# A change to a kernel

A Trainium2 kernel in Tile. Each change is traced through the code before it is run; then its result is given, and at the end why.

## The inputs

From the reference program:

~~~python
kernel_name = 'mk_conv_preact_d2_conv_nhwc32_4b165c'
def setup_inputs(seed: int = 0):
    np.random.seed(seed)
    _w = jnp.asarray
    def _rec_inputs():
        import jax
        import jax.numpy as jnp
        _gk = jax.random.key(seed)
        x = -0.0002928 + 1 * jax.random.normal(jax.random.fold_in(_gk, 1), (16, 256, 32, 32), jnp.float32)
        return x
    x = _rec_inputs()
    def _L0_conv_setup():
        import jax, jax.numpy as jnp
        import numpy as np
        B, C, W, H = (16, 256, 32, 32)
        HEADS = 4
        key = jax.random.key(seed)
        ks = jax.random.split(key, 9)
        d = C // HEADS
        return {'x': jax.random.normal(ks[0], (B, C, W, H), jnp.float32), 'Wq': jax.random.normal(ks[1], (C, C), jnp.float32) * 0.05, 'bq': jax.random.normal(ks[2], (C,), jnp.float32) * 0.05, 'Wk': jax.random.normal(ks[3], (C, C), jnp.float32) * 0.05, 'bk': jax.random.normal(ks[4], (C,), jnp.float32) * 0.05, 'Wv': jax.random.normal(ks[5], (C, C), jnp.float32) * 0.05, 'bv': jax.random.normal(ks[6], (C,), jnp.float32) * 0.05, 'rel_h': jax.random.normal(ks[7], (1, HEADS, d, 1, H), jnp.float32), 'rel_w': jax.random.normal(ks[8], (1, HEADS, d, W, 1), jnp.float32)}
    _L0_conv_all = _L0_conv_setup()
    _L0_conv_in = {k: v for k, v in _L0_conv_all.items() if k in ('Wq', 'bq', 'Wk', 'bk', 'Wv', 'bv', 'rel_h', 'rel_w', )}
    del _L0_conv_all
    def _L1_conv_setup():
        import jax, jax.numpy as jnp
        import numpy as np
        B, C, W, H = (16, 256, 32, 32)
        HEADS = 4
        key = jax.random.key(seed)
        ks = jax.random.split(key, 9)
        d = C // HEADS
        return {'x': jax.random.normal(ks[0], (B, C, W, H), jnp.float32), 'Wq': jax.random.normal(ks[1], (C, C), jnp.float32) * 0.05, 'bq': jax.random.normal(ks[2], (C,), jnp.float32) * 0.05, 'Wk': jax.random.normal(ks[3], (C, C), jnp.float32) * 0.05, 'bk': jax.random.normal(ks[4], (C,), jnp.float32) * 0.05, 'Wv': jax.random.normal(ks[5], (C, C), jnp.float32) * 0.05, 'bv': jax.random.normal(ks[6], (C,), jnp.float32) * 0.05, 'rel_h': jax.random.normal(ks[7], (1, HEADS, d, 1, H), jnp.float32), 'rel_w': jax.random.normal(ks[8], (1, HEADS, d, W, 1), jnp.float32)}
    _L1_conv_all = _L1_conv_setup()
    _L1_conv_in = {k: v for k, v in _L1_conv_all.items() if k in ('Wq', 'bq', 'Wk', 'bk', 'Wv', 'bv', 'rel_h', 'rel_w', )}
    del _L1_conv_all
    return {
        "x": x,
        "L0_conv_Wq": _L0_conv_in["Wq"],
        "L0_conv_bq": _L0_conv_in["bq"],
        "L0_conv_Wk": _L0_conv_in["Wk"],
        "L0_conv_bk": _L0_conv_in["bk"],
        "L0_conv_Wv": _L0_conv_in["Wv"],
        "L0_conv_bv": _L0_conv_in["bv"],
        "L0_conv_rel_h": _L0_conv_in["rel_h"],
        "L0_conv_rel_w": _L0_conv_in["rel_w"],
        "L1_conv_Wq": _L1_conv_in["Wq"],
        "L1_conv_bq": _L1_conv_in["bq"],
        "L1_conv_Wk": _L1_conv_in["Wk"],
        "L1_conv_bk": _L1_conv_in["bk"],
        "L1_conv_Wv": _L1_conv_in["Wv"],
        "L1_conv_bv": _L1_conv_in["bv"],
        "L1_conv_rel_h": _L1_conv_in["rel_h"],
        "L1_conv_rel_w": _L1_conv_in["rel_w"],
    }
~~~

## The kernel

This version passes the check below. Parts that the changes do not touch are left out, as marked.

~~~python
from contextlib import ExitStack
from itertools import chain
import concourse.bass as bass
import concourse.tile as tile
from concourse import mybir
from concourse.masks import make_identity
from concourse._compat import with_exitstack
F32 = mybir.dt.float32
F32R = mybir.dt.float32r
I32 = mybir.dt.int32
AF = mybir.ActivationFunctionType
ALU = mybir.AluOpType
AX = mybir.AxisListType
P = 128
HALF = 512
G = 16
EPS = 1e-5
SHIFT = 36.0
DEN_LO = 1e-22
DEN_HI = 1e24
class Shape:
    def __init__(self, x, layers):
        self.B, self.C, self.W, self.H = x.shape
        self.N = self.W * self.H
        self.NL = len(layers)
        self.HEADS = layers[0]["rel_h"].shape[1]
        self.D = self.C // self.HEADS
        self.CC = self.C // P
        self.NT = self.N // P
        self.NH = self.N // HALF
        self.GT = self.H // G
        self.COUNT = self.C * self.W * self.GT
        assert (self.D, self.CC, self.NT, self.NH, self.NL) == (64, 2, 8, 2, 2)
def flat(ap):
    return ap.rearrange("p w h -> p (w h)")
def rows(t, h):
    return t.rearrange("p c (w h) -> p (c w) h", h=h)
@with_exitstack
def fast_path(ctx, tc, sh, x, out, W, den_all):
    nc = tc.nc
    B, C, H, N, CC, NT, NH, D, GT = (
        sh.B, sh.C, sh.H, sh.N, sh.CC, sh.NT, sh.NH, sh.D, sh.GT
# ... lines 43 to 49 stand in the diff
    small = ctx.enter_context(tc.tile_pool(name="small", bufs=2))
# ... lines 51 to 62 stand in the diff
        for cc in range(CC):
            nc.sync.dma_start(xt[b][:, cc, :], flat(x[b, cc * P : (cc + 1) * P]))
    units = [(b, 0) for b in range(3)]
    for b in range(3, B):
# ... lines 67 to 112 stand in the diff
        nc.gpsimd.tensor_tensor(shift, negs.pop(u), rstd, ALU.mult)
        rss[u] = (rstd, shift)
        xns[u] = gnpool.tile([P, CC, N], F32, tag="gn", name=f"xn_{u}")
    def norm_apply(u, gs):
        rstd, shift = rss[u]
        for g in gs:
            nc.scalar.activation(
                grouped(xns[u], g),
                grouped(xt[units[u][0]], g),
                AF.Identity,
# ... lines 123 to 147 stand in the diff
                    stop=(cc == CC - 1),
# ... lines 149 to 190 stand in the diff
        if g == 0:
            vts[u] = vpool.tile([P, NT, C], F32, tag="v", name=f"v_{u}")
        pv = psum2(f"pv_{u}_{g}").rearrange("p a (b c) -> p (a b) c", c=C)
        for i in range(4):
            t = 4 * g + i
            for cc in range(CC):
                nc.tensor.matmul(
                    pv[:, i, :],
                    xns[u][:, cc, t * P : (t + 1) * P],
                    W.wv[l][:, cc, :],
                    start=(cc == 0 and i % 2 == 0),
                    stop=(cc == CC - 1 and i % 2 == 1),
                    skip_group_check=True,
                )
        def out_of_psum():
            nc.scalar.copy(vts[u][:, 4 * g : 4 * g + 4, :], pv)
        return out_of_psum
# ... lines 208 to 216 stand in the diff
            ab[:, :, H + half * XH : H + (half + 1) * XH]
            .unsqueeze(3)
            .to_broadcast([P, 2, XH, H]),
            ALU.add,
        )
# ... lines 222 to 246 stand in the diff
    def add_up(blk, j):
        u, pr, half = blk
        if j == 0:
            return
        if j == 1:
            accs[blk] = apool.tile([P, 2, HALF], F32, tag="acc", name=f"acc_{u}_{pr}_{half}")
# ... lines 253 to 302 stand in the diff
        xs = xt[b][:, pr, half * HALF : (half + 1) * HALF]
        o = outs.pop(blk)
        nc.vector.tensor_tensor(o, o, rdens.pop(blk), ALU.mult)
        nc.vector.scalar_tensor_tensor(xs, o, W.bv[l][:, pr : pr + 1], xs, ALU.add, ALU.add)
        if l == NL - 1 and half == NH - 1:
            nc.sync.dma_start(flat(out[b, pr * P : (pr + 1) * P]), xt[b][:, pr, :])
    blocks = [(u, pr, half) for u in range(NU) for pr in range(CC) for half in range(NH)]
    for n, blk in enumerate(blocks):
# ... lines 311 to 394 stand in the diff
    nc = tc.nc
    C, H, N, CC, NT, NH, D, GT, HEADS = (
        sh.C, sh.H, sh.N, sh.CC, sh.NT, sh.NH, sh.D, sh.GT, sh.HEADS
    )
    one = ctx.enter_context(tc.tile_pool(name="g_one", bufs=1))
    gn = ctx.enter_context(tc.tile_pool(name="g_gn", bufs=2))
    work = ctx.enter_context(tc.tile_pool(name="g_work", bufs=2))
    pp = ctx.enter_context(tc.tile_pool(name="g_p", bufs=5))
    ps2 = ctx.enter_context(tc.tile_pool(name="g_ps", bufs=2, space=bass.MemoryType.PSUM))
    ps1 = ctx.enter_context(tc.tile_pool(name="g_pt", bufs=2, space=bass.MemoryType.PSUM))
    pso = ctx.enter_context(tc.tile_pool(name="g_po", bufs=2, space=bass.MemoryType.PSUM))
    rel = []
    for l, lw in enumerate(layers):
        rel_l = one.tile([P, CC, N], F32, tag=f"rel{l}", name=f"g_rel{l}")
        for hd in range(HEADS):
            r0, pr = (hd % 2) * D, hd // 2
            rh = work.tile([P, H], F32, tag="rh", name=f"g_rh{l}{hd}")
            rw = work.tile([P, sh.W], F32, tag="rw", name=f"g_rw{l}{hd}")
            nc.sync.dma_start(rh[r0 : r0 + D], lw["rel_h"][0, hd].rearrange("d x y -> d (x y)"))
            nc.sync.dma_start(rw[r0 : r0 + D], lw["rel_w"][0, hd].rearrange("d x y -> d (x y)"))
            nc.vector.tensor_tensor(
                rel_l[r0 : r0 + D, pr, :].rearrange("p (w y) -> p w y", y=H),
                rh[r0 : r0 + D].unsqueeze(1).to_broadcast([D, sh.W, H]),
                rw[r0 : r0 + D].unsqueeze(2).to_broadcast([D, sh.W, H]),
                ALU.add,
            )
        rel.append(rel_l)
    def group_mean(src, name):
        red = work.tile([P, CC, G], F32, tag="red", name=f"g_red{name}")
        for cc in range(CC):
            nc.vector.tensor_reduce(
                red[:, cc, :],
                src[:, cc, :].rearrange("p (w g t) -> p g w t", g=G, t=GT),
                AX.XY,
                ALU.add,
            )
        pm = ps1.tile([P, HALF], F32, tag="t", name=f"g_pm{name}")
        for cc in range(CC):
            nc.tensor.matmul(
                pm[:, :G], W.avg, red[:, cc, :], start=(cc == 0), stop=(cc == CC - 1)
            )
        return pm[:, :G].unsqueeze(2).to_broadcast([P, G, GT])
    def per_column(t):
        return t.unsqueeze(1).to_broadcast([P, CC * sh.W, H])
    def layer(xb, l):
        pm = group_mean(xb, f"m{l}")
        mean = work.tile([P, H], F32, tag="mean", name=f"g_mean{l}")
        nc.vector.tensor_copy(mean.rearrange("p (g t) -> p g t", t=GT), pm)
        xc = gn.tile([P, CC, N], F32, tag="gn", name=f"g_xc{l}")
        nc.gpsimd.tensor_tensor(rows(xc, H), rows(xb, H), per_column(mean), ALU.subtract)
        sq = gn.tile([P, CC, N], F32, tag="gn", name=f"g_sq{l}")
        nc.gpsimd.tensor_tensor(sq, xc, xc, ALU.mult)
        pv = group_mean(sq, f"v{l}")
        var = work.tile([P, H], F32, tag="var", name=f"g_var{l}")
        nc.vector.tensor_scalar(
            var.rearrange("p (g t) -> p g t", t=GT), pv, EPS, None, ALU.add
        )
        rstd = work.tile([P, H], F32, tag="rstd", name=f"g_rstd{l}")
        nc.gpsimd.tensor_tensor(rstd, var, W.mhalf, ALU.pow)
        nc.gpsimd.tensor_tensor(rows(xc, H), rows(xc, H), per_column(rstd), ALU.mult)
        vt = one.tile([P, NT, C], F32, tag="v", name=f"g_v{l}")
        for t in range(NT):
            pt = ps1.tile([P, HALF], F32, tag="t", name=f"g_pv{l}{t}")
            for cc in range(CC):
                nc.tensor.matmul(
                    pt[:, :C],
                    xc[:, cc, t * P : (t + 1) * P],
                    W.wv[l][:, cc, :],
                    start=(cc == 0),
                    stop=(cc == CC - 1),
                )
            nc.scalar.copy(vt[:, t, :], pt[:, :C])
        kq = {}
        for pr in range(CC):
            for which, w, bias in (("k", W.wk, W.bk), ("q", W.wq, W.bq)):
                pk = ps2.tile([P, NH, HALF], F32, tag="s", name=f"g_p{which}{l}{pr}")
                for nh in range(NH):
                    for cc in range(CC):
                        nc.tensor.matmul(
                            pk[:, nh, :],
                            w[l][:, cc, pr * P : (pr + 1) * P],
                            xc[:, cc, nh * HALF : (nh + 1) * HALF],
# ... lines 477 to 479 left out
                t = one.tile([P, N], F32, tag=f"{which}{pr}", name=f"g_{which}{l}{pr}")
                nc.scalar.activation(
                    t.rearrange("p (a n) -> p a n", a=NH),
                    pk,
                    AF.Identity,
                    bias=bias[l][:, pr : pr + 1],
                )
                kq[which, pr] = t
        for hd in range(HEADS):
            for half in range(NH):
                block(xb, l, hd, half, kq, vt)
    def block(xb, l, hd, half, kq, vt):
        r0, pr = (hd % 2) * D, hd // 2
        rs = slice(r0, r0 + D)
        name = f"{l}_{hd}_{half}"
        ps_ = []
        for s in range(HALF // P):
            i0 = half * HALF + s * P
            ps = ps2.tile([P, NH, HALF], F32, tag="s", name=f"g_ps{name}_{s}")
            for nh in range(NH):
                jc = slice(nh * HALF, (nh + 1) * HALF)
                nc.tensor.matmul(
                    ps[:, nh, :], kq["q", pr][rs, i0 : i0 + P], kq["k", pr][rs, jc],
                    start=True, stop=False,
                )
                nc.tensor.matmul(
                    ps[:, nh, :], rel[l][rs, pr, i0 : i0 + P], kq["q", pr][rs, jc],
                    start=False, stop=True,
                )
            nmax = work.tile([P, 1], F32, tag="nmax", name=f"g_nmax{name}_{s}")
            nc.vector.tensor_reduce(nmax, ps, AX.XY, ALU.max, negate=True)
            p = pp.tile([P, N], F32, tag="p", name=f"g_p{name}_{s}")
            den = work.tile([P, 1], F32, tag="den", name=f"g_den{name}_{s}")
            nc.scalar.activation(
                p.rearrange("p (a n) -> p a n", a=NH), ps, AF.Exp, bias=nmax, accum_out=den
            )
            rden = work.tile([P, 1], F32, tag="rden", name=f"g_rden{name}_{s}")
            nc.vector.reciprocal(rden, den)
            nc.vector.tensor_scalar(p, p, rden, None, ALU.mult)
            ps_.append(p)
        po = pso.tile([P, HALF], F32, tag="o", name=f"g_po{name}")
        for j in range(NT):
            pt = ps1.tile([P, HALF], F32, tag="t", name=f"g_pt{name}_{j}")
            for s, p in enumerate(ps_):
                nc.tensor.transpose(
                    pt[:, s * P : (s + 1) * P], p[:, j * P : (j + 1) * P], W.ident
                )
            at = work.tile([P, HALF], F32, tag="at", name=f"g_at{name}_{j}")
            nc.vector.tensor_copy(at, pt)
            nc.tensor.matmul(
                po,
                vt[:, j, pr * P : (pr + 1) * P],
                at,
                start=(j == 0),
                stop=(j == NT - 1),
            )
        xs = xb[rs, pr, half * HALF : (half + 1) * HALF]
        nc.vector.scalar_tensor_tensor(
            xs, po[rs, :], W.bv[l][rs, pr : pr + 1], xs, ALU.add, ALU.add
        )
    with tc.For_i(0, sh.B, 1) as b:
        xb = one.tile([P, CC, N], F32, tag="x", name="g_x")
        for cc in range(CC):
            nc.sync.dma_start(
                xb[:, cc, :],
                x[bass.ds(b, 1), cc * P : (cc + 1) * P].rearrange("o p w h -> p (o w h)"),
            )
        for l in range(sh.NL):
            layer(xb, l)
        for cc in range(CC):
            nc.sync.dma_start(
                out[bass.ds(b, 1), cc * P : (cc + 1) * P].rearrange("o p w h -> p (o w h)"),
                xb[:, cc, :],
            )
class Weights:
    pass
@with_exitstack
def load_weights(ctx, tc, sh, layers, const):
    nc = tc.nc
    C, N, CC, D, HEADS, H = sh.C, sh.N, sh.CC, sh.D, sh.HEADS, sh.H
    stage = ctx.enter_context(tc.tile_pool(name="w_stage", bufs=3))
    psum = ctx.enter_context(tc.tile_pool(name="w_psum", bufs=2, space=bass.MemoryType.PSUM))
    W = Weights()
    W.ident = const.tile([P, P], F32, tag="ident", name="ident")
    make_identity(nc, W.ident)
    W.avg = const.tile([P, P], F32, tag="avg", name="avg")
    nc.vector.memset(W.avg, 1.0 / sh.COUNT)
    W.ones = const.tile([P, P], F32, tag="ones", name="ones")
    nc.vector.memset(W.ones, 1.0)
    W.mhalf = const.tile([P, H], F32, tag="mhalf", name="mhalf")
    nc.vector.memset(W.mhalf, -0.5)
    W.shift = const.tile([P, 1], F32, tag="shift", name="shift")
# ... lines 572 to 585 stand in the diff
            wn = stage.tile([P, CC, C], F32, tag="wn", name=f"wn{li}{name}")
            nc.sync.dma_start(wn, lw[name].rearrange("(oc p) c -> p oc c", p=P))
            w = const.tile([P, CC, C], F32, tag=f"{name}{li}", name=f"{name}{li}")
            pw = psum.tile([P, CC, C], F32, tag="pw", name=f"pw{li}{name}")
            for cc in range(CC):
                for oc in range(CC):
                    nc.tensor.transpose(
                        pw[:, cc, oc * P : (oc + 1) * P],
                        wn[:, oc, cc * P : (cc + 1) * P],
                        W.ident,
                    )
            nc.vector.tensor_copy(w, pw)
            into.append(w)
        for name, into in (("bq", W.bq), ("bk", W.bk), ("bv", W.bv)):
            t = const.tile([P, CC], F32, tag=f"{name}{li}", name=f"{name}{li}")
            nc.sync.dma_start(t, lw[name].rearrange("(cc p) -> p cc", p=P))
            into.append(t)
        rel = const.tile([P, CC, P], F32, tag=f"rel{li}", name=f"rel{li}")
        nc.vector.memset(rel, 0.0)
        for hd in range(HEADS):
            r0, pr = (hd % 2) * D, hd // 2
            nc.sync.dma_start(
                rel[r0 : r0 + D, pr, r0 : r0 + H],
                lw["rel_h"][0, hd].rearrange("d x y -> d (x y)"),
            )
            nc.sync.dma_start(
                rel[r0 : r0 + D, pr, r0 + H : r0 + H + sh.W],
                lw["rel_w"][0, hd].rearrange("d x y -> d (x y)"),
            )
        W.rel.append(rel)
    return W
@with_exitstack
def kernel_body(
    ctx: ExitStack,
    tc: tile.TileContext,
    x: bass.AP,
    layers: list,
    out: bass.AP,
):
    nc = tc.nc
    sh = Shape(x, layers)
    const = ctx.enter_context(tc.tile_pool(name="const", bufs=1))
    nblk = sh.NL * sh.B * sh.CC * sh.NH
    den_all = const.tile([P, nblk, 8], F32, tag="den_all", name="den_all")
    W = load_weights(tc, sh, layers, const)
    with tc.manual_schedule():
        fast_path(tc, sh, x, out, W, den_all)
    with ExitStack() as s:
        pool = s.enter_context(tc.tile_pool(name="chk", bufs=1))
        psum = s.enter_context(
            tc.tile_pool(name="chk_ps", bufs=1, space=bass.MemoryType.PSUM)
        )
        flatden = den_all.rearrange("p n e -> p (n e)")
        low = pool.tile([P, nblk * 8], F32, tag="low", name="low")
        nc.vector.tensor_scalar(low, flatden, DEN_LO, None, ALU.is_ge)
        good = pool.tile([P, nblk * 8], F32, tag="good", name="good")
        nc.vector.scalar_tensor_tensor(good, flatden, DEN_HI, low, ALU.is_le, ALU.mult)
        cnt = pool.tile([P, 1], F32, tag="cnt", name="cnt")
        nc.vector.tensor_reduce(cnt, good, AX.X, ALU.min)
        pc = psum.tile([P, 1], F32, tag="pc", name="pc")
        nc.tensor.matmul(pc[0:1, :], cnt, W.ones[:, 0:1], start=True, stop=True)
        flag = const.tile([1, 1], I32, tag="flag", name="flag")
        nc.vector.tensor_copy(flag, pc[0:1, :])
    ok = nc.values_load(flag[0:1, 0:1], min_val=0, max_val=P)
    with tc.If(ok < P):
        general_path(tc, sh, x, layers, out, W)
_PARTS = ["Wq", "bq", "Wk", "bk", "Wv", "bv", "rel_h", "rel_w"]
def kernel(**inputs):
    import numpy as _np
    import concourse.bacc as _bacc
    import concourse.tile as _tile
    from concourse import mybir as _mybir
    from concourse.bass_utils import run_bass_kernel_spmd as _run
    nc = _bacc.Bacc("TRN2", target_bir_lowering=False, num_devices=1)
    arrays = {}
    def given(name):
        a = _np.ascontiguousarray(inputs[name])
        arrays[f"in_{name}_dram"] = a
        return nc.dram_tensor(
            f"in_{name}_dram", a.shape, _mybir.dt.from_np(a.dtype), kind="ExternalInput"
# ... lines 666 to 673 left out
~~~

## The check

Each version is built for the chip and then run in the instruction-level simulator with its race detector on. The run must end, and the outputs must be finite and agree with the reference within bounds. A version can fail by a data race, a semaphore race, a deadlock, NaN or inf, wrong values, a read of memory that it has not written, or a refusal by the build. The simulator fills memory that was never written with NaN and refuses most reads of bytes that still belong to an earlier tile. Tile gives a tile its slot at its first write; tiles of one tag take their slots in the order in which the code first writes them, while other ready work may be reordered; a deadlock over slots is found when the kernel is built.

## Change 1, to the kernel above

~~~diff
--- before.py
+++ after.py
@@ -43,7 +43,6 @@
     )
     NL = sh.NL
     Q = NT // 2
-    SEEDED = Q - 1
     XH = HALF // H
     xpool = ctx.enter_context(tc.tile_pool(name="xpool", bufs=4))
     gnpool = ctx.enter_context(tc.tile_pool(name="gnpool", bufs=2))
@@ -51,12 +50,12 @@
     kqpool = ctx.enter_context(tc.tile_pool(name="kqpool", bufs=2))
     vpool = ctx.enter_context(tc.tile_pool(name="vpool", bufs=2))
     ppool = ctx.enter_context(tc.tile_pool(name="ppool", bufs=12))
-    apool = ctx.enter_context(tc.tile_pool(name="apool", bufs=2))
+    apool = ctx.enter_context(tc.tile_pool(name="apool", bufs=3))
     fpool = ctx.enter_context(tc.tile_pool(name="fpool", bufs=2))
+    opool = ctx.enter_context(tc.tile_pool(name="opool", bufs=4))
     dpool = ctx.enter_context(tc.tile_pool(name="dpool", bufs=2, space=bass.MemoryType.DRAM))
     ps_s = ctx.enter_context(tc.tile_pool(name="ps_s", bufs=3, space=bass.MemoryType.PSUM))
     ps_o = ctx.enter_context(tc.tile_pool(name="ps_o", bufs=1, space=bass.MemoryType.PSUM))
-    ps_m = ctx.enter_context(tc.tile_pool(name="ps_m", bufs=1, space=bass.MemoryType.PSUM))
     xt = {}
     def load_x(b):
         xt[b] = xpool.tile([P, CC, N], F32, tag="x", name=f"x_{b}")
@@ -67,46 +66,41 @@
         units += [(b - 3, 1), (b, 0)]
     units += [(b, 1) for b in range(B - 3, B)]
     NU = len(units)
-    ks, qs, abt, abh, abl, vts, xns = {}, {}, {}, {}, {}, {}, {}
+    ks, qs, abt, vts, xns = {}, {}, {}, {}, {}
     def psum2(name):
         return ps_s.tile([P, 2, HALF], F32, tag="s", name=name)
+    def psum_out(name):
+        return ps_o.tile([P, 2, HALF], F32, tag="o", name=name)
     reds, negs, sums, rss = {}, {}, {}, {}
     def grouped(t, g):
         return t.rearrange("p c (w g t) -> p g (c w) t", g=G, t=GT)[:, g]
-    def norm_sum(u, cc):
-        if cc == 0:
-            reds[u] = small.tile([P, CC, G], F32, tag="red", name=f"red_{u}")
-        nc.vector.tensor_reduce(
-            reds[u][:, cc, :],
-            xt[units[u][0]][:, cc, :].rearrange("p (w g t) -> p g w t", g=G, t=GT),
-            AX.XY,
-            ALU.add,
+    def of_group(u, g, func, into, **bias):
+        junk = small.tile([P, CC * sh.W, GT], F32, tag="junk", name=f"junk_{u}_{g}")
+        nc.scalar.activation(
+            junk, grouped(xt[units[u][0]], g), func, accum_out=into[:, g : g + 1], **bias
         )
-    def norm_mean(u):
-        red = reds.pop(u)
-        pm = ps_m.tile([P, HALF], F32, tag="m", name=f"pm_{u}")
-        for cc in range(CC):
+    def norm_sums(u, gs):
+        if u not in reds:
+            reds[u] = small.tile([P, G], F32, tag="red", name=f"red_{u}")
+        for g in gs:
+            of_group(u, g, AF.Identity, reds[u])
+    def mean_of_rows(pm, red):
+        for h in range(2):
             nc.tensor.matmul(
-                pm[:, :G], W.avg, red[:, cc, :], start=(cc == 0), stop=(cc == CC - 1)
-            )
+                pm[h * D : (h + 1) * D, :], W.avg[:, :D], red, start=True, stop=True
+            )
+    def norm_mean(u, pm):
+        mean_of_rows(pm, reds.pop(u))
         negs[u] = small.tile([P, G], F32, tag="neg", name=f"neg_{u}")
-        nc.scalar.mul(negs[u], pm[:, :G], -1.0)
+        nc.scalar.mul(negs[u], pm, -1.0)
         sums[u] = small.tile([P, G], F32, tag="sum", name=f"sum_{u}")
     def norm_squares(u, gs):
         for g in gs:
-            junk = small.tile([P, CC * sh.W, GT], F32, tag="junk", name=f"junk_{u}_{g}")
-            nc.scalar.activation(
-                junk,
-                grouped(xt[units[u][0]], g),
-                AF.Square,
-                bias=negs[u][:, g : g + 1],
-                accum_out=sums[u][:, g : g + 1],
-            )
-    def norm_var(u):
-        pm = ps_m.tile([P, HALF], F32, tag="m", name=f"pv_{u}")
-        nc.tensor.matmul(pm[:, :G], W.avg, sums.pop(u), start=True, stop=True)
+            of_group(u, g, AF.Square, sums[u], bias=negs[u][:, g : g + 1])
+    def norm_var(u, pm):
+        mean_of_rows(pm, sums.pop(u))
         var = small.tile([P, G], F32, tag="var", name=f"var_{u}")
-        nc.scalar.activation(var, pm[:, :G], AF.Identity, bias=W.eps)
+        nc.scalar.activation(var, pm, AF.Identity, bias=W.eps)
         rstd = small.tile([P, G], F32, tag="rstd", name=f"rstd_{u}")
         nc.gpsimd.tensor_tensor(rstd, var, W.mhalf[:, :G], ALU.pow)
         shift = small.tile([P, G], F32, tag="nshift", name=f"nshift_{u}")
@@ -123,25 +117,14 @@
                 bias=shift[:, g : g + 1],
                 scale=rstd[:, g : g + 1],
             )
-    class Banks:
-        def __init__(self, name, of_scores):
-            if of_scores:
-                self.both = psum2(name)
-                self.bank = [self.both[:, a, :] for a in range(2)]
-            else:
-                self.both = None
-                self.bank = [
-                    ps_m.tile([P, HALF], F32, tag="m", name=f"{name}_m"),
-                    ps_o.tile([P, HALF], F32, tag="o", name=f"{name}_o"),
-                ]
-    def project(u, pr, which, of_scores):
+    def project(u, pr, which, banks=psum2):
         l = units[u][1]
         w, bias = (W.wk, W.bk) if which == "k" else (W.wq, W.bq)
-        pk = Banks(f"p{which}_{u}_{pr}", of_scores)
+        pk = banks(f"p{which}_{u}_{pr}")
         for nh in range(NH):
             for cc in range(CC):
                 nc.tensor.matmul(
-                    pk.bank[nh],
+                    pk[:, nh, :],
                     w[l][:, cc, pr * P : (pr + 1) * P],
                     xns[u][:, cc, nh * HALF : (nh + 1) * HALF],
                     start=(cc == 0),
@@ -149,42 +132,26 @@
                 )
         def out_of_psum():
             t = kqpool.tile([P, N], F32, tag=which, name=f"{which}_{u}_{pr}")
-            halves = t.rearrange("p (a n) -> p a n", a=NH)
-            b = bias[l][:, pr : pr + 1]
-            if of_scores:
-                nc.scalar.activation(halves, pk.both, AF.Identity, bias=b)
-            else:
-                for nh in range(NH):
-                    nc.scalar.activation(halves[:, nh, :], pk.bank[nh], AF.Identity, bias=b)
+            nc.scalar.activation(
+                t.rearrange("p (a n) -> p a n", a=NH), pk, AF.Identity, bias=bias[l][:, pr : pr + 1]
+            )
             (ks if which == "k" else qs)[u, pr] = t
         return out_of_psum
     def positions(u, pr):
         l = units[u][1]
-        pa = Banks(f"pa_{u}_{pr}", False)
-        q = qs[u, pr]
+        pa = psum2(f"pa_{u}_{pr}").rearrange("p a (e r) -> p (a e) r", r=P)
         for j in range(NT):
-            at, e = divmod(j, Q)
-            o = pa.bank[at][:, e * P : (e + 1) * P]
-            chunk = q[:, j * P : (j + 1) * P]
-            rel = W.rel[l][:, pr, :]
-            a, b = (chunk, rel) if e < SEEDED else (rel, chunk)
-            nc.tensor.matmul(o, a, b, start=True, stop=True)
+            nc.tensor.matmul(
+                pa[:, j, :],
+                qs[u, pr][:, j * P : (j + 1) * P],
+                W.rel[l][:, pr, :],
+                start=(j % Q == 0),
+                stop=(j % Q == Q - 1),
+                skip_group_check=True,
+            )
         def out_of_psum():
-            t = kqpool.tile([P, 2, SEEDED * P], F32, tag="abt", name=f"abt_{u}_{pr}")
-            hi = kqpool.tile([P, 2, P], F32R, tag="hi", name=f"hi_{u}_{pr}")
-            lo = kqpool.tile([P, 2, P], F32R, tag="lo", name=f"lo_{u}_{pr}")
-            for at in range(2):
-                last = pa.bank[at][:, SEEDED * P :]
-                nc.scalar.copy(t[:, at, :], pa.bank[at][:, : SEEDED * P])
-                nc.scalar.copy(hi[:, at, :], last)
-            abt[u, pr], abh[u, pr], abl[u, pr] = t, hi, lo
-            def low_half():
-                for at in range(2):
-                    last = pa.bank[at][:, SEEDED * P :]
-                    nc.vector.tensor_tensor(
-                        lo[:, at, :], last, hi.bitcast(F32)[:, at, :], ALU.subtract
-                    )
-            return low_half
+            abt[u, pr] = kqpool.tile([P, NT, P], F32, tag="abt", name=f"abt_{u}_{pr}")
+            nc.scalar.copy(abt[u, pr], pa)
         return out_of_psum
     def values(u, g):
         l = units[u][1]
@@ -208,9 +175,8 @@
     seeds, probs, accs, outs = {}, {}, {}, {}
     def seed(blk, j):
         u, pr, half = blk
-        ps = psum2(f"ps_{u}_{pr}_{half}_{j}")
-        at, e = divmod(j, Q)
-        ab = abt[u, pr][:, at, e * P : (e + 1) * P].rearrange("p (h r) -> p h r", h=2)
+        ps = (psum_out if j in (Q - 1, Q) else psum2)(f"ps_{u}_{pr}_{half}_{j}")
+        ab = abt[u, pr][:, j, :].rearrange("p (h r) -> p h r", h=2)
         nc.vector.tensor_tensor(
             ps.rearrange("p h (w y) -> p h w y", y=H),
             ab[:, :, :H].unsqueeze(2).to_broadcast([P, 2, XH, H]),
@@ -222,25 +188,17 @@
         seeds[blk, j] = ps
     def scores(blk, j):
         u, pr, half = blk
-        ps = seeds.pop((blk, j), None)
-        seeded = ps is not None
-        if not seeded:
-            ps = psum2(f"ps_{u}_{pr}_{half}_{j}")
-        jc = slice(j * P, (j + 1) * P)
-        ic = slice(half * HALF, (half + 1) * HALF)
-        hs = [slice(0, D), slice(D, P)]
+        ps = seeds.pop((blk, j))
         for h in range(2):
+            hs = slice(h * D, (h + 1) * D)
             nc.tensor.matmul(
-                ps[:, h, :], ks[u, pr][hs[h], jc], qs[u, pr][hs[h], ic],
-                start=not seeded, stop=seeded, skip_group_check=seeded,
-            )
-        if not seeded:
-            for part, last in ((abh, False), (abl, True)):
-                for h in range(2):
-                    nc.tensor.matmul(
-                        ps[:, h, :], part[u, pr][hs[h], j // Q, :], W.pick[hs[h], ic],
-                        start=False, stop=last,
-                    )
+                ps[:, h, :],
+                ks[u, pr][hs, j * P : (j + 1) * P],
+                qs[u, pr][hs, half * HALF : (half + 1) * HALF],
+                start=False,
+                stop=True,
+                skip_group_check=True,
+            )
         p = ppool.tile([P, 2, HALF], F32, tag="p", name=f"p_{u}_{pr}_{half}_{j}")
         nc.scalar.activation(p, ps, AF.Exp, bias=W.shift)
         probs[blk, j] = p
@@ -253,50 +211,58 @@
             nc.vector.tensor_tensor(accs[blk], probs[blk, 0], probs[blk, 1], ALU.add)
         else:
             nc.vector.tensor_tensor(accs[blk], accs[blk], probs[blk, j], ALU.add)
-    pos = {}
-    def attend(blk, js):
+    def attend(blk, po, js):
         u, pr, half = blk
-        if js[0] == 0:
-            pos[blk] = ps_o.tile([P, HALF], F32, tag="o", name=f"po_{u}_{pr}_{half}")
         for j in js:
-            p = probs.pop((blk, j))
+            p = probs[blk, j]
             for h in range(2):
                 c0 = pr * P + h * D
                 nc.tensor.matmul(
-                    pos[blk][h * D : (h + 1) * D, :],
+                    po[h * D : (h + 1) * D, :],
                     vts[u][:, j, c0 : c0 + D],
                     p[:, h, :],
                     start=(j == 0),
                     stop=(j == NT - 1),
                 )
-    def sums_of_p(blk):
+    index, rdens, dens = {}, {}, {}
+    def take_out(blk, po):
         u, pr, half = blk
-        name = f"{u}_{pr}_{half}"
-        pd = ps_m.tile([P, HALF], F32, tag="m", name=f"pd_{name}")
-        acc = accs.pop(blk)
-        for h in range(2):
-            nc.tensor.matmul(
-                pd[h * D : (h + 1) * D, :], W.ones[:, :D], acc[:, h, :], start=True, stop=True
-            )
-        outs[blk] = fpool.tile([P, HALF], F32, tag="ou", name=f"ou_{name}")
-        nc.scalar.copy(outs[blk], pos.pop(blk))
-        den = fpool.tile([P, HALF], F32, tag="den", name=f"den_{name}")
+        outs[blk] = opool.tile([P, HALF], F32, tag="ou", name=f"ou_{u}_{pr}_{half}")
+        nc.scalar.copy(outs[blk], po)
+    def sums_of_p(two, pd):
+        R = P // 4
+        for x, blk in enumerate(two):
+            acc = accs.pop(blk)
+            for h in range(2):
+                r0 = (2 * x + h) * R
+                nc.tensor.matmul(
+                    pd[r0 : r0 + R, :], W.ones[:, :R], acc[:, h, :],
+                    start=True, stop=True, tile_position=(0, r0),
+                )
+    def take_sums_out(two, pd):
+        u, pr, _ = two[0]
+        R = P // 4
+        den = fpool.tile([P, HALF], F32, tag="den", name=f"den_{u}_{pr}")
         nc.scalar.copy(den, pd)
-        for h in range(2):
-            nc.sync.dma_start(den_all[h * D : (h + 1) * D, index[blk], :], den[h * D : h * D + 1, :])
-    index, rdens = {}, {}
-    def reciprocals(blk):
-        u, pr, half = blk
-        name = f"{u}_{pr}_{half}"
-        r8 = fpool.tile([P, 8], F32, tag="r8", name=f"r8_{name}")
-        nc.vector.reciprocal(r8, den_all[:, index[blk], :])
-        rd = dpool.tile([2, HALF], F32, tag="rd", name=f"rd_{name}")
-        nc.sync.dma_start(rd.rearrange("h (a b) -> (h a) b", b=8), r8)
-        rdens[blk] = fpool.tile([P, HALF], F32, tag="rden", name=f"rden_{name}")
-        for h in range(2):
-            nc.sync.dma_start(
-                rdens[blk][h * D : (h + 1) * D, :], rd[h : h + 1, :].to_broadcast([D, HALF])
-            )
+        for x, blk in enumerate(two):
+            for h in range(2):
+                r0 = (2 * x + h) * R
+                nc.sync.dma_start(
+                    den_all[h * D : (h + 1) * D, index[blk], :], den[r0 : r0 + 1, :]
+                )
+    def reciprocals(two):
+        u, pr, _ = two[0]
+        n = index[two[0]]
+        r8 = fpool.tile([P, 2, 8], F32, tag="r8", name=f"r8_{u}_{pr}")
+        nc.vector.reciprocal(r8, den_all[:, n : n + 2, :])
+        for x, blk in enumerate(two):
+            rd = dpool.tile([2, HALF], F32, tag="rd", name=f"rd_{u}_{pr}_{x}")
+            nc.sync.dma_start(rd.rearrange("h (a b) -> (h a) b", b=8), r8[:, x, :])
+            rdens[blk] = opool.tile([P, HALF], F32, tag="rden", name=f"rden_{u}_{pr}_{x}")
+            for h in range(2):
+                nc.sync.dma_start(
+                    rdens[blk][h * D : (h + 1) * D, :], rd[h : h + 1, :].to_broadcast([D, HALF])
+                )
     def finish(blk):
         u, pr, half = blk
         b, l = units[u]
@@ -311,84 +277,130 @@
         index[blk] = n
     BPU = CC * NH
     FIRST, SECOND = list(range(Q)), list(range(Q, NT))
+    GROUPS = (range(G // 2), range(G // 2, G))
     def nothing():
         return None
     def prepare(u, b):
         if b == 0:
-            return values(u, 1), project(u, 1, "q", False)
+            return values(u, 1), project(u, 1, "q")
         if b == 1:
-            return project(u, 1, "k", True), positions(u, 1)
-        if u + 1 == len(units):
+            return project(u, 1, "k"), positions(u, 1)
+        if u + 1 == NU:
             return nothing, nothing
         if b == 2:
-            return project(u + 1, 0, "q", True), project(u + 1, 0, "k", False)
+            return project(u + 1, 0, "q"), project(u + 1, 0, "k")
         return values(u + 1, 0), positions(u + 1, 0)
     def block(n):
         blk = blocks[n]
         u, b = divmod(n, BPU)
-        nxt = u + 1 < NU
-        new = [(blocks[n + 1], j) for j in FIRST[:SEEDED]] if n + 1 < len(blocks) else []
+        half = blk[2]
+        before = blocks[n - 2 : n] if half == 0 and n > 0 else None
+        after = blocks[n + 1] if n + 1 < len(blocks) else None
+        one, two = u + 1 < NU, u + 2 < NU
+        seed(blk, Q - 1)
+        if half == 1:
+            add_up(blocks[n - 1], NT - 1)
         for j in FIRST:
             scores(blk, j)
-        if b == 1 and u + 2 < NU and units[u + 2][0] not in xt:
-            load_x(units[u + 2][0])
-        if nxt and b == 0:
-            norm_mean(u + 1)
-        if nxt and b == 1:
-            norm_var(u + 1)
+        if b == 2 and u + 3 < NU and units[u + 3][0] not in xt:
+            load_x(units[u + 3][0])
         first, second = prepare(u, b)
-        if nxt and b == 0:
-            norm_squares(u + 1, range(G // 2))
+        if b == 0 and one:
+            norm_apply(u + 1, GROUPS[0])
+        if b == 1 and two:
+            norm_sums(u + 2, GROUPS[1])
+        if b >= 2 and two:
+            norm_squares(u + 2, GROUPS[b - 2])
         first()
+        second()
         add_up(blk, 1)
-        if n > 0:
-            reciprocals(blocks[n - 1])
+        if before:
+            reciprocals(before)
         seed(blk, Q)
         seed(blk, Q + 1)
         add_up(blk, 2)
         add_up(blk, 3)
         seed(blk, Q + 2)
-        low_half = second()
+        if before:
+            finish(before[0])
+        seed(blk, Q + 3)
+        if before:
+            finish(before[1])
         for j in SECOND:
             scores(blk, j)
-        if nxt and b == 0:
-            norm_squares(u + 1, range(G // 2, G))
-        if nxt and b == 1:
-            norm_apply(u + 1, range(G))
-        if low_half is not None:
-            low_half()
-        if n > 0:
-            finish(blocks[n - 1])
-        add_up(blk, Q)
-        add_up(blk, Q + 1)
-        for e in range(SEEDED):
-            if new:
-                seed(*new[e])
-            if e < SEEDED - 1:
-                add_up(blk, Q + 2 + e)
-        if u + 2 < NU and b >= 2:
-            norm_sum(u + 2, b - 2)
-        attend(blk, FIRST + SECOND)
-        sums_of_p(blk)
+        po = psum_out(f"po_{n}")
+        attend(blk, po[:, 0, :], FIRST)
+        if two and b == 1:
+            norm_mean(u + 2, po[:, 1, :G])
+        if two and b == 3:
+            norm_var(u + 2, po[:, 1, :G])
+        attend(blk, po[:, 0, :], SECOND)
+        if b == 0 and two:
+            norm_sums(u + 2, GROUPS[0])
+        if b == 1 and one:
+            norm_apply(u + 1, GROUPS[1])
+        take_out(blk, po[:, 0, :])
+        add_up(blk, 4)
+        add_up(blk, 5)
+        if after:
+            seed(after, 0)
+        add_up(blk, 6)
+        if after:
+            seed(after, 1)
+        if half == 1:
+            add_up(blk, 7)
+        if after:
+            seed(after, 2)
+        if half == 1:
+            sums_of_p(blocks[n - 1 : n + 1], po[:, 1, :])
+            take_sums_out(blocks[n - 1 : n + 1], po[:, 1, :])
     for b in range(3):
         load_x(b)
-    for cc in range(CC):
-        norm_sum(0, cc)
-    norm_mean(0)
-    norm_squares(0, range(G))
-    norm_var(0)
-    norm_apply(0, range(G))
-    project(0, 0, "q", True)()
-    positions(0, 0)()()
-    project(0, 0, "k", True)()
+    def by_group(t):
+        return t.rearrange("p c (w g t) -> p (c w) g t", g=G, t=GT)
+    def spread(t):
+        return t.unsqueeze(1).unsqueeze(3).to_broadcast([P, CC * sh.W, G, GT])
+    def reduced(src, name):
+        red = small.tile([P, CC, G], F32, tag=name, name=name)
+        for cc in range(CC):
+            nc.vector.tensor_reduce(
+                red[:, cc, :],
+                src[:, cc, :].rearrange("p (w g t) -> p g w t", g=G, t=GT),
+                AX.XY,
+                ALU.add,
+            )
+        return red
+    def mean_of(pm, red):
+        for cc in range(CC):
+            nc.tensor.matmul(pm, W.avg, red[:, cc, :], start=(cc == 0), stop=(cc == CC - 1))
+    pm0, pm1 = psum2("pm_0"), psum_out("pm_1")
+    mean_of(pm0[:, 0, :G], reduced(xt[0], "first_red"))
+    neg = small.tile([P, G], F32, tag="first_neg", name="first_neg")
+    nc.scalar.mul(neg, pm0[:, 0, :G], -1.0)
+    sq = gnpool.tile([P, CC, N], F32, tag="gn", name="first_sq")
+    xns[0] = gnpool.tile([P, CC, N], F32, tag="gn", name="xn_0")
+    nc.vector.tensor_tensor(by_group(xns[0]), by_group(xt[0]), spread(neg), ALU.add)
+    nc.vector.tensor_tensor(sq, xns[0], xns[0], ALU.mult)
+    norm_sums(1, range(G))
+    norm_mean(1, pm1[:, 0, :G])
+    mean_of(pm0[:, 1, :G], reduced(sq, "first_sums"))
+    var = small.tile([P, G], F32, tag="first_var", name="first_var")
+    nc.vector.tensor_scalar(var, pm0[:, 1, :G], EPS, None, ALU.add)
+    rstd = small.tile([P, G], F32, tag="first_rstd", name="first_rstd")
+    nc.gpsimd.tensor_tensor(rstd, var, W.mhalf[:, :G], ALU.pow)
+    nc.vector.tensor_tensor(by_group(xns[0]), by_group(xns[0]), spread(rstd), ALU.mult)
+    norm_squares(1, range(G))
+    project(0, 0, "q")()
+    positions(0, 0)()
+    norm_var(1, pm1[:, 1, :G])
+    project(0, 0, "k", psum_out)()
     values(0, 0)()
-    for e in range(SEEDED):
-        seed(blocks[0], e)
-    for cc in range(CC):
-        norm_sum(1, cc)
+    for j in range(Q - 1):
+        seed(blocks[0], j)
     for n in range(len(blocks)):
         block(n)
-    reciprocals(blocks[-1])
+    reciprocals(blocks[-2:])
+    finish(blocks[-2])
     finish(blocks[-1])
 @with_exitstack
 def general_path(ctx, tc, sh, x, layers, out, W):
@@ -572,14 +584,6 @@
     nc.vector.memset(W.shift, -SHIFT)
     W.eps = const.tile([P, 1], F32, tag="eps", name="eps")
     nc.vector.memset(W.eps, EPS)
-    W.pick = const.tile([P, N], F32R, tag="pick", name="pick")
-    for r0 in range(0, P, 32):
-        eye = W.ident[r0 : r0 + 32, r0 : r0 + 32]
-        dim = 1 if (r0 // 32) % 2 == 0 else 2
-        nc.vector.tensor_copy(
-            W.pick[r0 : r0 + 32, :].rearrange("p (w y) -> p w y", y=H),
-            eye.unsqueeze(dim).to_broadcast([32, sh.W, H]),
-        )
     W.wk, W.wq, W.wv, W.bk, W.bq, W.bv, W.rel = [], [], [], [], [], [], []
     for li, lw in enumerate(layers):
         for name, into in (("Wq", W.wq), ("Wk", W.wk), ("Wv", W.wv)):
~~~

### Trace

1. The hunks, in the diff's order.
- `SEEDED` goes, with the hi/lo halves.
- `apool` goes from 2 to 3 buffers and `opool` (4 buffers, tags `ou` and `rden`) is new. `ps_m` goes and tag `o` becomes two banks. `xpool` stays at `bufs=4`.
- Statistics come from ScalarE accumulations (`norm_sums`, `norm_squares`). Means go into a passed PSUM slice, one 64-row half at a time.
- `Banks` goes, so `project` and `positions` use `psum2`. `abt` becomes `[P, NT, P]`.
- Every score tile is seeded. j=3 and j=4 use tag `o`, the others tag `s`.
- `attend`, `take_out`, `sums_of_p`, `take_sums_out` and `reciprocals` work on a shared `po` and on pairs of blocks.
- `block(n)` is reordered. `load_x` moves from b==1 for unit u+2 to b==2 for unit u+3. Statistics run for u+2 and applies for u+1.
- The prologue normalises unit 0 on VectorE.
- `W.pick` is removed.

2. PSUM space. Tag `s` takes 3 × 4 KiB and tag `o` takes 1 × 4 KiB, so 16 KiB, all eight banks. `w_psum` belongs to `load_weights`, which has returned by then. `chk_ps` opens after `fast_path`. This closes.

3. SBUF space in KiB. xpool 32, gn 16, kqpool 24, vpool 16, ppool 48, apool 12, fpool about 4, opool 16: 168. Weights take 12, rel 2, den_all 4, and the small constants and `junk` a few more. The total is below 208 by well over 5 KiB.

4. Are the written-bits set under each seed? The Trainium skill's PSUM page says a `first_mm` clears the whole bank for the quadrants it writes, and that VectorE writes change no bits. On tag `s`, `project` covers 512 columns per bank. `values` starts at i%2==0 and fills both 256-column halves. `positions` starts at j%4==0 and fills four 128-column chunks. Each leaves all columns set. Scores with `start=False` write all 512.
On tag `o`, `norm_mean` and `norm_var` on `po[:, 1, :G]` leave only 16 columns set. They run at b==1 and b==3, which have half==1, and there `sums_of_p` writes all 512 columns in four 32-row strips afterwards. With half==0, bank 1 keeps the bits of the j=4 scores.
In the prologue, pm1's slot is next used by `project(0, 0, "k", psum_out)`, a full write. pm0 is followed on tag `s` by q, positions and values. In slot rotation values takes pm0's slot, before the three seeds. The bits hold under that rotation.

5. Tag `s` in a block. Seeds 0..2 hold three slots and seed 3 holds `o`. Scores 0..3 free them. `prepare` takes two slots, then seeds 5, 6 and 7 take three, each freed by an earlier copy or exp. Seed 4 takes `o` after exp 3. `po` takes `o` after exp 4. The next block's seed 3 takes `o` after `take_out` and `take_sums_out`, which come earlier. No cycle appears here.

6. Tags `p`, `acc`, `gn`. Block n holds 8 of 12 `p` tiles and block n+1 takes 4 more in its first half. The late `add_up(blocks[n - 1], NT - 1)` stands before its scores. At most two `acc` tiles are unfinished. `xn_1` takes its slot in block 0, after the readers of `first_sq` in the prologue. All close.

7. Is the x read by `norm_sums(u + 2)` complete? Unit 3 is (0,1). At u=1, b=0 both calls of `finish` for unit 0's last pair stand before `norm_sums(3, GROUPS[0])`. This closes. Operand pairs such as `r8[:, x, :]` and `index[two[0]]` cover consecutive n, since the blocks of a pair differ only in half.

8. `load_x`. The units are 0:(0,0), 1:(1,0), 2:(2,0), 3:(0,1), 4:(3,0), 5:(1,1), 6:(4,0). The new condition is `if b == 2 and u + 3 < NU and units[u + 3][0] not in xt`.
- u=0: unit 3 is batch 0, already in `xt`.
- u=1: unit 4 is batch 3, loaded into the fourth slot.
- u=2: unit 5 is batch 1, present.
- u=3: unit 6 is batch 4, a fifth tile of tag `x` with four slots.

Has x_0 been released at u=3, b=2? Unit 3 is (0,1) and is in flight. At that block `finish(before[0])` and `finish(before[1])` for its pr=0 pair stand after the load. Its pr=1 pair finishes in unit 4, b=0, where `finish` updates `xs` and issues `nc.sync.dma_start(flat(out[b, ...]), xt[b][:, pr, :])`. All these accesses to x_0 follow the first write of x_4 in the code. x_1, x_2 and x_3 are also still needed, by units 5, 7 and 4. No slot is free.

9. Can the load simply wait? It is a `nc.sync.dma_start`. The wait would be for x_0's last readers. The first of them is the pr=0 `finish`, which needs `rdens`. That is filled in the same block by `nc.sync.dma_start(rdens[blk]...)` from `rd`, itself written by a sync DMA from `r8`. Those DMAs stand behind the load on the same issuing engine. The Trainium skill's DMA page says a semaphore wait happens on the issuing sequencer before dispatch, so DMAs behind a blocked load are not issued. The load waits for `finish`, `finish` waits for `rden`, and `rden`'s DMA waits behind the load.

10. Could reordering break the cycle? The fast path runs under `with tc.manual_schedule():`, which reads as keeping the written order. If the load were allowed to slip behind the last store of x_0 in unit 4, b=0, its first reader `norm_sums(6, GROUPS[0])` at that block's end would still be served, and no cycle would remain. The verdict rests on the written order being kept. The old code loaded batch 4 at u=4, b=1, one block after that `finish`, so it never needed such slipping.

11. Remaining places. PE writes in `po` bank 1 and ScalarE reads in bank 0 are different banks. `den` rows 0, 32, 64 and 96 match the strips of `sums_of_p`. In `spread(neg)` the partition dim is first and the free dims are three. No fault is found.

12. Ranking. The fifth x tile in four slots at unit 3, b=2, comes with a closed wait through the sync queue and is present on every schedule in written order. The slot rotation of pm0 is only a possible fault. The forecast is a deadlock over the `x` slots, probably found at build.

Verdict before the run: it deadlocks (chance of passing: 15 in 100).

### Result

The version deadlocked.

~~~text
DeadlockException: Deadlock detected!
Tile x_4_2182 (needed by I-2183, InstDMACopy from kernel.py::63) is waiting for a slot of tag 'x' of pool 'xpool' (bufs=4); all of that tag's slots are held by x_0_205, x_1_208, x_2_211, x_3_1143.
If the tiles on a line above must be live at the same time, raise bufs= for their tag or give some of them another tag.
  line 674, in kernel: with _tile.TileContext(nc) as tc:
~~~

## Trying a fix

Steps 8 and 9 found it: `x_4_2182` is the fifth tile of tag `x`, with `bufs=4` all held by `x_0_205` to `x_3_1143`. The early `load_x` for u+3 needs five live tiles; a fifth slot supplies that and keeps the earlier load.

~~~diff
--- before.py
+++ after.py
@@ -45,5 +45,5 @@
     Q = NT // 2
     XH = HALF // H
-    xpool = ctx.enter_context(tc.tile_pool(name="xpool", bufs=4))
+    xpool = ctx.enter_context(tc.tile_pool(name="xpool", bufs=5))
     gnpool = ctx.enter_context(tc.tile_pool(name="gnpool", bufs=2))
     small = ctx.enter_context(tc.tile_pool(name="small", bufs=2))
~~~

x_4 takes the fifth slot at unit 3. x_5 loads at unit 5, b=2, after x_0's last store in unit 4, b=0, and every later load has the same gap, so five suffice. SBUF grows by 8 KiB to about 199 KiB, under 208. The remaining risk is a fault this one hid, chiefly the prologue's slot rotation of pm0: a seed on a slot with only 16 columns marked written would be overwritten. Chance of passing: 75 in 100.

The patched version passed the check.

The run confirms that five slots of tag `x` suffice and that nothing behind the deadlock fails the check; the patched version was not run on a chip. The patch cures the fault for the check, adds no ordering, and keeps the earlier load and every other part of the change. It gives up 8 KiB of SBUF per partition. The run passed as a whole: no hunk was tested alone, so none is proven separately.

## Why change 1 failed

A tile's first write needs a free slot of its tag. That rule comes from the message and from the slot behaviour stated with the check. Under `tc.manual_schedule()` it decides the case once each holder's last use stands after the load on the same engine, as the `nc.sync` stores of the output do here. The closed wait through the sync queue is a likely second edge, which the message does not name.

The kernel before the change loaded unit u+2 at `b == 1`. Batch 4 then came in unit 4, one block after the last store of batch 0, and four slots were enough.

On a chip. The build stops while the instructions are being ordered, so no program exists and nothing reaches a chip.

The trace in hindsight. Step 8 decided it: its count of live tiles and its place for the release of batch 0 both hold. Recounted: 168 KiB for the listed pools, and 176 with the fifth x tile. Step 10 rested on a reading of `manual_schedule` as "keeping the written order"; the deadlock agrees with it. Step 12's doubt about the slot rotation of pm0 did not show as a fault in the simulator: the patched version has the same prologue and passes.

To carry over. When a change moves a prefetch earlier or to a farther unit under a manual schedule, list the tiles of that tag still live at the new place, each until its last use (here the store of the output), and compare the count including the new one with `bufs`.
